# A change to a kernel

A Trainium2 kernel in raw Bass for eight cores. Each change is traced through the code before it is run; then its result is given, and at the end why.

## The inputs

From the reference program:

~~~python
kernel_name = 'mk_prb_d1_jaxref_1024_72dfa4'
~~~

The reference program's inputs, by name, type and shape, before any split over the cores:

~~~text
L0_attn_x: float32 [4, 4096, 1024]
L0_attn_qkv_w: float32 [1024, 3072]
L0_attn_qkv_b: float32 [3072]
L0_attn_rq_w: float32 [1024, 256]
L0_attn_rq_b: float32 [256]
L0_attn_rkv_w: float32 [1024, 512]
L0_attn_rkv_b: float32 [512]
L0_attn_rout_w: float32 [256, 1024]
L0_attn_rout_b: float32 [1024]
L0_attn_out_w: float32 [1024, 1024]
L0_attn_out_b: float32 [1024]
L0_attn_gl_w: float32 [64, 1]
L0_attn_gr_w: float32 [64, 1]
L0_ffn_w_gate: float32 [4096, 1024]
L0_ffn_w_up: float32 [4096, 1024]
L0_ffn_w_down: float32 [1024, 4096]
~~~

## The kernel

This version passes the check below. Parts that the changes do not touch are left out, as marked.

~~~python
import numpy as np
import ml_dtypes
from contextlib import ExitStack
import concourse.bass as bass
import concourse.mybir as mybir
from concourse.bass_utils import run_bass_kernel_spmd
from concourse.alu_op_type import AluOpType as Alu
F32 = mybir.dt.float32
BF16 = mybir.dt.bfloat16
F16 = mybir.dt.float16
I16 = mybir.dt.int16
FP8 = mybir.dt.float8e4
AFT = mybir.ActivationFunctionType
AX = mybir.AxisListType
D = 1024
S = 4096
B = 4
NH = 16
HD = 64
WIN = 128
LD = 256
LH = 4
NLAT = 64
INNER = 4096
T = 2048
NT = 16
NEG = -1.0e9
C_H = 12609024.0
H_OFF = 1536.0
EPS = 1e-5
ARENA0 = 23552
ARENA_CAP = 229376
NXB = 9
def build_nc():
    nc = bass.Bass("TRN2", target_bir_lowering=False)
    def din(name, shape, dt=F32):
        return nc.dram_tensor(name, list(shape), dt, kind="ExternalInput").ap()
# ... lines 38 to 61 left out
    y = nc.dram_tensor("y", [T, D], F32, kind="ExternalOutput").ap()
    xq_scr = nc.dram_tensor("xq_scr", [NT, 128, D], BF16, kind="Internal").ap()
    attn_scr = nc.dram_tensor("attn_scr", [NT, 128, D], F32, kind="Internal").ap()
    def nbytes(shape, dt):
        size = 1 if dt == FP8 else 2 if dt in (BF16, F16) else 4
        return int(np.prod(shape[1:])) * size
    def AT(name, shape, dt, off):
        assert off % 32 == 0, (name, off)
        assert off + nbytes(shape, dt) <= ARENA_CAP - ARENA0, name
        t = nc.alloc_sbuf_tensor_at(name, list(shape), dt, offset=ARENA0 + off)
        return t.ap()
    cursor = [0]
    def NEXT(name, shape, dt):
        off = cursor[0]
        cursor[0] = (off + nbytes(shape, dt) + 31) // 32 * 32
        return AT(name, shape, dt, off)
# ... lines 78 to 105 left out
    XN = NEXT("XN", [128, 17, 8, 128], BF16)
# ... lines 107 to 110 left out
    RVO = NEXT("RVO", [128, 2, D], BF16)
# ... lines 112 to 116 left out
    k_fm = NEXT("k_fm", [128, 3, 8, 128], BF16)
    vext = NEXT("vext", [128, 3, NH, 66], BF16)
    P = NEXT("P", [128, 2, 4, 256], BF16)
    PT = NEXT("PT", [128, 2, 8, 128], BF16)
    lsf = NEXT("lsf", [128, 4, 64], F32)
    lpb = NEXT("lpb", [128, 256], BF16)
    lpT = NEXT("lpT", [128, 2, 128], BF16)
    slabA = NEXT("slabA", [128, 4, 1024], F32)
    ROLL1 = cursor[0]
    AVs = NEXT("AVs", [128, NH, 66], F32)
    rem = NEXT("rem", [128, D], F32)
    m1 = NEXT("m1", [128, D], BF16)
    m2 = NEXT("m2", [128, D], BF16)
    mixT = NEXT("mixT", [128, 8, 128], BF16)
    OB0 = cursor[0]
    obuf = NEXT("obuf", [128, 2, D], F32)
    XR0 = cursor[0]
    xres = NEXT("xres", [128, 2, D], F32)
    smax = NEXT("smax", [128, 2, 4], F32)
    lm = NEXT("lm", [128, 4], F32)
    lr = NEXT("lr", [128, 4], F32)
    rs = NEXT("rs", [128, NH], F32)
    zt = NEXT("zt", [128, NH], F32)
    et = NEXT("et", [128, NH], F32)
    ga = NEXT("ga", [128, NH], F32)
    gb = NEXT("gb", [128, NH], F32)
    rgl = NEXT("rgl", [128, NH], F32)
    bst = NEXT("bst", [128, 5, 2, 6], F32)
    mvv = NEXT("mvv", [128, 2, 5, 2], F32)
    ve = NEXT("ve", [128, 2, 5], F32)
    sd = NEXT("sd", [128, 2, 5], F32)
    r0 = NEXT("r0", [128, 5], F32)
    tt = NEXT("tt", [128, 5], F32)
    rr = NEXT("rr", [128, 2, 5], F32)
    nm = NEXT("nm", [128, 2, 5], F32)
    amx = NEXT("amx", [128, 5], F32)
    amn = NEXT("amn", [128, 5], F32)
    sq = NEXT("sq", [128, 2, 5], F32)
    xb = AT("xb", [128, NXB, D], F32, ROLL0)
    xnb = AT("xnb", [128, 3, D], BF16, ROLL0 + 4096 * NXB)
    assert ROLL0 + 4096 * NXB + 6144 <= ROLL1
    xqt = AT("xqt", [128, 4, D], BF16, XR0)
    wtmp = AT("wtmp", [128, NH, HD], F32, ROLL1)
    rkvw = AT("rkvw", [128, 8, 2 * LD], BF16, OB0)
    CX0 = OB0 - 3 * 2048 - 4096
    Wrout = AT("Wrout", [128, 2, D], BF16, CX0)
    pooled = AT("pooled", [128, D], BF16, CX0 + 4096)
    pooledT = AT("pooledT", [128, 8, 64], BF16, CX0 + 6144)
    rvz = AT("rvz", [128, 2, 2, 64], BF16, CX0 + 8192)
    poolz = AT("poolz", [128, 196], BF16, CX0 + 8192 + 512)
    WD = AT("WD", [128, 32, D], FP8, XN0)
    XQ = AT("XQ", [128, 4, 8, 128], BF16, F0)
    assert F0 + 8192 <= XN0
    F1 = XN0 + 34816
    WG = AT("WG", [128, 8, 8, 512], FP8, F1)
    WU = AT("WU", [128, 8, 8, 512], FP8, F1 + 32768)
    H = AT("H", [128, 3, INNER], F32, F1 + 65536)
# ... lines 174 to 179 left out
    psum = nc.alloc_psum_tensor("psum", [128, 4096], F32).ap()
    pb = [psum[:, 512 * i:512 * i + 512] for i in range(8)]
    pd = psum[:, 2048:3072]
    es = ExitStack()
    def sem(name):
        return es.enter_context(nc.semaphore(name))
    def sem2(name):
        return [sem(name + "0"), sem(name + "1")]
# ... lines 188 to 191 left out
    def stage_start(e, n):
        e.wait_ge(pe_done, n)
        e.wait_ge(act_done, n)
        e.wait_ge(dve_done, n)
        e.wait_ge(pool_done, n)
    def stage_end(e, own):
        e.drain().then_inc(own, 1)
# ... lines 199 to 220 left out
    GROUPS = [list(range(0, 5))] + [list(range(a, a + 4))
                                    for a in range(5, 33, 4)]
    NG = len(GROUPS)
    def x_src(j):
        if j == 0:
            return x_halo[:, :]
        if j <= NT:
            return x_own[128 * (j - 1):128 * j, :]
        return x_other[128 * (j - 17):128 * (j - 16), :]
    def is_own(j):
        return 1 <= j <= NT
    def sp_ln(e):
# ... lines 233 to 235 left out
        for j in range(33):
# ... lines 237 to 248 left out
            if j == 8:
# ... lines 250 to 256 left out
                ]:
                    e.dma_start(out=dst, in_=src).then_inc(const_in, 16)
    def dve_ln(e):
        n = 0
        e.memset(onesf[:, :], 1.0)
        e.memset(wsc[:, :], 0.0).then_inc(ones_ready, 1)
        for g, js in enumerate(GROUPS):
# ... lines 264 to 279 left out
            e.tensor_scalar(out=ve[:, b, 0:m], in0=mvv[:, b, 0:m, 1],
                            scalar1=EPS, scalar2=None,
                            op0=Alu.add).then_inc(ve_ready, 1)
            for k in own:
                e.tensor_scalar(out=xb[:, js[k] % NXB, :],
# ... lines 285 to 299 left out
            e.tensor_scalar(out=tt[:, 0:m], in0=tt[:, 0:m], scalar1=-0.5,
                            scalar2=1.5, op0=Alu.mult,
                            op1=Alu.add).then_inc(ln_step, 1)
            n += 1
            e.wait_ge(ln_step, n)
# ... lines 305 to 313 left out
            if own:
# ... lines 315 to 329 left out
                e.tensor_scalar(out=amn[:, lo:hi], in0=amn[:, lo:hi],
                                scalar1=1e-5, scalar2=None,
                                op0=Alu.max).then_inc(ln_step, 1)
                n += 1
                e.wait_ge(ln_step, n)
# ... lines 335 to 346 left out
        def x_copy(j):
            e.wait_ge(xt_mm, j + 1)
            e.copy(XN[:, j, :, :].rearrange("p a n -> p (a n)"),
                   pb[j % 4].bitcast(BF16)).then_inc(x_evac, 1)
        def xq_copy(i):
            e.wait_ge(xqt_mm, i + 1)
            if i >= 4:
                e.wait_ge(xq_out[i % 4], 16 * (i // 4))
            e.activation(out=xqt[:, i % 4, :], in_=pb[6 + i % 2].bitcast(F16),
                         func=AFT.Copy, bias=-H_OFF).then_inc(xq_evac, 1)
# ... lines 357 to 429 left out
    def pool_ln(e):
        w3 = qkv_w.rearrange("(c p) n -> p c n", p=128)
        for c in (2, 1, 0):
            e.dma_start(out=Wqkv[:, :, 1024 * c:1024 * c + 1024],
                        in_=w3[:, :, 1024 * c:1024 * c + 1024]
                        ).then_inc(wv_in if c == 2 else wq_in, 16)
        e.dma_start(out=rkvw[:, :, :], in_=rkv_w.rearrange(
            "(c p) n -> p c n", p=128)).then_inc(wq_in, 16)
# ... lines 438 to 446 left out
        for r in range(10):
# ... lines 448 to 453 left out
            e.tensor_tensor(
                out=wtmp[:, :, :],
                in0=row.rearrange("p (h d) -> p h d", h=NH),
                in1=glgr[:, 1 if r == 9 else 0, :].unsqueeze(1).broadcast_to(
                    [128, NH, HD]), op=Alu.mult).then_inc(gd_step, 1)
            n += 1
            for w in (32, 16, 8, 4, 2, 1):
                e.wait_ge(gd_step, n)
                out = wtmp[:, :, 0:w] if w > 1 else dst.unsqueeze(2)
                e.tensor_tensor(out=out, in0=wtmp[:, :, 0:w],
                                in1=wtmp[:, :, w:2 * w],
                                op=Alu.add).then_inc(gd_step, 1)
                n += 1
        e.wait_ge(wq_in, 16 * 6)
    init_ready = sem("init_ready")
    ab_in = [sem("ab_in%d" % i) for i in range(4)]
    abs_done = sem("abs_done")
    abs_sum = sem("abs_sum")
    wd_scale = sem("wd_scale")
    wd_round = sem("wd_round")
    wd_clip = sem("wd_clip")
    xr_in = sem2("xr_in")
    pl_evac = sem("pl_evac")
    pl_tr = sem("pl_tr")
    pl_fm = sem("pl_fm")
    lkv_mm = sem("lkv_mm")
    rkz_ready = sem("rkz_ready")
    rvo_mm = sem("rvo_mm")
# ... lines 482 to 490 left out
    rq_evac = sem("rq_evac")
# ... lines 492 to 502 left out
    lstep = sem("lstep")
    lnorm = sem("lnorm")
    lt_mm = sem("lt_mm")
    lt_evac = sem("lt_evac")
    r_mm = sem("r_mm")
    r_evac = sem("r_evac")
    gstep = sem("gstep")
    z_gate = sem("z_gate")
    e_gate = sem("e_gate")
    m1_done = sem("m1_done")
    m2_done = sem("m2_done")
    mt_mm = sem("mt_mm")
    mt_evac = sem("mt_evac")
    o_mm = sem("o_mm")
    o_evac = sem("o_evac")
    o_out = sem2("o_out")
    def s_view(p):
        return psum[:, 1024 * p:1024 * p + 1024].rearrange(
            "p (b h j) -> p h b j", b=2, h=4)
    SPLIT = ([(0, 9)] * 5 + [(4, 5)] * 6 + [(2, 7)] * 3 + [(2, 0)] +
             [(8, 0)] * 2)
    EARLY = 16
    PIECE0 = [sum(a + c for c, a in SPLIT[:t]) for t in range(NT + 2)]
    ABS0 = [sum(a for c, a in SPLIT[:t]) for t in range(NT + 2)]
    CNV0 = [sum(c for c, a in SPLIT[:t]) for t in range(NT + 2)]
    assert ABS0[NT - 1] == 96 and CNV0[NT + 1] == 32 + EARLY
    DOWN_T = 4
    GU_T = 14
    def piece_kind(t, k):
        c = SPLIT[t][0]
        return (False, CNV0[t] + k) if k < c else (True, ABS0[t] + k - c)
    def half_slab(m, sl):
        src = (wd_l, wg_l, wu_l)[m]
        return src[sl // 2, :, 1024 * (sl % 2):1024 * (sl % 2) + 1024]
    def gu_piece(idx):
        nt, q = divmod(idx, 8)
        return half_slab(1 + q // 4, 4 * nt + q % 4)
    def gu_place(idx):
        nt, q = divmod(idx, 8)
        k0 = 2 * (q % 4)
        return (WG, WU)[q // 4][:, nt, k0:k0 + 2, :]
    def slab_ints(buf):
        return buf.bitcast(I16).rearrange(
            "p (n two) -> p n two", two=2)[:, :, 0]
    def sp_attn(e):
        def pieces(t):
            for k in range(sum(SPLIT[t])):
                p = PIECE0[t] + k
                if p >= 4:
                    u = max(u for u in range(NT + 1) if PIECE0[u] <= p - 4)
                    of_abs, n = piece_kind(u, p - 4 - PIECE0[u])
                    if of_abs:
                        e.wait_ge(abs_done, n + 1)
                    elif n < 32:
                        e.wait_ge(wd_clip, n + 1)
                    else:
                        e.wait_ge(slab_clip, n - 31)
                of_abs, n = piece_kind(t, k)
                if of_abs:
                    src = half_slab(n // 32, n % 32)
                elif n < 32:
                    src = half_slab(0, n)
                else:
                    src = gu_piece(n - 32)
                e.dma_start(out=slabA[:, p % 4, :], in_=src
                            ).then_inc(ab_in[p % 4], 16)
        for t in range(NT):
            if t >= 2:
                e.wait_ge(o_evac, 2 * (t - 1))
            e.dma_start(out=xres[:, t % 2, :],
                        in_=x_own[128 * t:128 * t + 128, :]
                        ).then_inc(xr_in[t % 2], 16)
            pieces(t)
        e.wait_ge(rq_evac, NT + 1)
        for t in range(4):
            e.dma_start(out=XQ[:, t, :, :].rearrange("p a n -> p (a n)"),
                        in_=xq_scr[t, :, :]).then_inc(xqf_in[t], 16)
        pieces(NT)
    def pe_attn(e):
        def qk_chunk(bank, col, half, j):
            for oc in range(4):
                c0 = col + 512 * half + 128 * oc
                for kk in range(8):
                    inst = e.matmul(bank[:, 128 * oc:128 * oc + 128],
                                    Wqkv[:, kk, c0:c0 + 128], XN[:, j, kk, :],
                                    start=(kk == 0), stop=(kk == 7))
            return inst
        def v_chunk(bank, half, j):
            c0 = 2048 + 512 * half
            for kk in range(8):
                inst = e.matmul(bank[:, :], XN[:, j, kk, :],
                                Wqkv[:, kk, c0:c0 + 512],
                                start=(kk == 0), stop=(kk == 7))
            return inst
        def vgate_chunk(bank, j):
            for kk in range(8):
                inst = e.matmul(bank[:, 256:272], XN[:, j, kk, :],
                                Wvg[:, kk, :], start=(kk == 0),
                                stop=(kk == 7))
            return inst
        def rq_chunk(bank, j):
            for oc in range(2):
                for kk in range(8):
                    inst = e.matmul(bank[:, 128 * oc:128 * oc + 128],
                                    Wrq[:, kk, 128 * oc:128 * oc + 128],
                                    XN[:, j, kk, :], start=(kk == 0),
                                    stop=(kk == 7))
            return inst
# ... lines 611 to 630 left out
        def p_turn(t, g):
            bank = pb[4].bitcast(BF16)
            for i in range(4):
                for kc in range(2):
                    o = 128 * (2 * i + kc)
                    inst = e.transpose(bank[:, o:o + 128],
                                       P[:, g % 2, i, 128 * kc:128 * kc + 128],
                                       identb[:, :])
            inst.then_inc(t_mm, 1)
        def values(t, g):
            for i in range(4):
                h = 8 * (g // 2) + 2 * i + g % 2
                for kc in range(2):
                    inst = e.matmul(pb[5][:, 66 * i:66 * i + 66],
                                    PT[:, g % 2, 2 * i + kc, :],
                                    vext[:, (t + 1 - kc) % 3, h, :],
                                    start=(kc == 0), stop=(kc == 1))
            inst.then_inc(a_mm, 1)
        def remote(half):
            for pair in range(2):
                inst = e.matmul(pb[6 + half][:, :], lpT[:, pair, :],
                                RVO[:, pair, 512 * half:512 * half + 512],
                                start=(pair == 0), stop=(pair == 1))
            inst.then_inc(r_mm, 1)
# ... lines 655 to 669 left out
        for oc in range(4):
            for kk in range(8):
                inst = e.matmul(pb[5][:, 64 * oc:64 * oc + 64],
                                rkvw[:, kk, 128 * oc:128 * oc + 128],
                                pooledT[:, kk, :], start=(kk == 0),
                                stop=(kk == 7))
        inst.then_inc(lkv_mm, 1)
        e.wait_ge(v_evac, 1)
        vgate_chunk(pb[6], 0).then_inc(rq_mm, 1)
        e.wait_ge(v_evac, 2)
        qk_chunk(pb[7], 1024, 0, 1).then_inc(k_mm, 1)
        e.wait_ge(rq_evac, 1)
        qk_chunk(pb[6], 1024, 1, 1).then_inc(k_mm, 1)
        e.wait_ge(rkz_ready, 1)
# ... lines 684 to 700 left out
        for t in range(NT + 1):
# ... lines 702 to 704 left out
            if now:
# ... lines 706 to 711 left out
                scores(t, 0)
                e.wait_ge(rq_evac, t + 2)
                e.wait_ge(v_evac, 2 * t + 4)
                e.wait_ge(r_evac, 2 * t)
                e.matmul(pb[6][:, 0:256], identb[:, :],
                         latmask_t[:, t, :].unsqueeze(1).broadcast_to(
# ... lines 718 to 741 left out
            if prev:
                e.wait_ge(m1_done, t)
                e.wait_ge(m2_done, t)
                for half in range(2):
                    if half == 0 and nxt:
# ... lines 747 to 749 left out
                    elif half == 0:
                        e.wait_ge(r_evac, 2 * t)
                    elif nxt:
                        e.wait_ge(q_evac, 2 * t + 3)
                    else:
                        e.wait_ge(rq_evac, t + 2)
                    for c in range(4):
                        f = slice(512 * half + 128 * c,
# ... lines 758 to 761 left out
                        inst = e.matmul(dst, m2[:, f], identb[:, :],
                                        start=False, stop=True)
                    inst.then_inc(mt_mm, 1)
            if now:
                e.wait_ge(pt_evac, 4 * t + 2)
# ... lines 767 to 794 left out
            if nxt:
                if prev:
                    e.wait_ge(o_evac, 2 * t - 1)
                else:
                    e.wait_ge(q_evac, 2 * t + 3)
                v_chunk(pb[7], 0, t + 2).then_inc(v_mm, 1)
            if now:
                if prev:
                    e.wait_ge(o_evac, 2 * t)
                else:
                    e.wait_ge(q_evac, 2 * t + 4)
# ... lines 806 to 813 left out
                else:
                    e.wait_ge(o_evac, 2 * t - 1)
                remote(1)
            if nxt:
                e.wait_ge(r_evac, 2 * t + 1)
                v_chunk(pb[6], 1, t + 2).then_inc(v_mm, 1)
            if now:
                e.wait_ge(pt_evac, 4 * t + 4)
                e.wait_ge(a_evac, 4 * t + 3)
                values(t, 3)
                e.wait_ge(r_evac, 2 * t + 2)
                if nxt:
                    rq_chunk(pb[7], t + 2)
# ... lines 827 to 840 left out
    def dve_attn(e):
        def k_copy(bank, half, j):
            e.wait_ge(k_mm, 2 * j + half + 1)
            e.tensor_tensor(
                out=k_fm[:, j % 3, 4 * half:4 * half + 4, :],
                in0=bank.rearrange("p (a n) -> p a n", a=4),
                in1=qkb[:, 8 + 4 * half:12 + 4 * half].unsqueeze(
                    2).broadcast_to([128, 4, 128]),
                op=Alu.add).then_inc(k_evac, 1)
        def q_copy(bank, half, t):
            e.wait_ge(q_mm, 2 * t + half + 1)
            e.scalar_tensor_tensor(
                out=q_fm[:, t % 2, 4 * half:4 * half + 4, :],
                in0=bank.rearrange("p (a n) -> p a n", a=4), scalar=0.125,
                in1=qkb[:, 4 * half:4 * half + 4].unsqueeze(
                    2).broadcast_to([128, 4, 128]),
                op0=Alu.mult, op1=Alu.add).then_inc(q_evac, 1)
        def v_copy(bank, half, j):
            e.wait_ge(v_mm, 2 * j + half + 1)
            sl = slice(512 * half, 512 * half + 512)
            e.tensor_tensor(
                out=vext[:, j % 3, 8 * half:8 * half + 8, 0:64],
                in0=bank.rearrange("p (h d) -> p h d", h=8),
                in1=vb[:, sl].rearrange("p (h d) -> p h d", h=8),
                op=Alu.add).then_inc(v_evac, 1)
        def rq_copy(bank, n, j, q, g):
            e.wait_ge(rq_mm, n + 1)
# ... lines 868 to 881 left out
            if q:
                last = e.scalar_tensor_tensor(
                    out=rq_fm[:, :, :],
                    in0=bank[:, 0:256].rearrange("p (a n) -> p a n", a=2),
                    scalar=0.125, in1=rqb[:, :].unsqueeze(2).broadcast_to(
                        [128, 2, 128]), op0=Alu.mult, op1=Alu.add)
            last.then_inc(rq_evac, 1)
            if w:
                e.wait_ge(rq_evac, n + 1)
                e.reciprocal(out=wsc[:, w[0]:w[1]],
                             in_=wsc[:, 3 + w[0]:3 + w[1]]
                             ).then_inc(wd_scale, 1)
        def row_max(t, g):
            e.wait_ge(s_mm, 2 * t + g // 2 + 1)
            e.tensor_reduce(out=smax[:, g % 2, :], in_=s_view(g % 2),
                            axis=AX.XY, op=Alu.max,
                            negate=True).then_inc(mx_done, 1)
        def pt_copy(t, g):
            e.wait_ge(t_mm, 4 * t + g + 1)
            if 4 * t + g >= 2:
                e.wait_ge(a_mm, 4 * t + g - 1)
            e.tensor_copy(PT[:, g % 2, :, :].rearrange("p a n -> p (a n)"),
                          pb[4].bitcast(BF16)).then_inc(pt_evac, 1)
# ... lines 905 to 908 left out
        for half in range(2):
# ... lines 910 to 921 left out
        v_copy(pb[7], 1, 0)
        e.wait_ge(lkv_mm, 1)
        for oc in range(2):
            for p in range(2):
# ... lines 926 to 930 left out
                inst = e.tensor_scalar(
                    out=rvz[rows, oc, p, :],
                    in0=pb[5][rows, 128 + 64 * oc:192 + 64 * oc],
                    scalar1=rkvb[rows, 2 + oc:3 + oc], scalar2=None,
                    op0=Alu.add)
        inst.then_inc(rkz_ready, 1)
        rq_copy(pb[6], 0, 0, False, False)
# ... lines 938 to 940 left out
        q_copy(pb[6], 1, 0)
        v_copy(pb[7], 0, 1)
        v_copy(pb[6], 1, 1)
        rq_copy(pb[7], 1, 1, True, False)
        e.wait_ge(rvo_ready, 1)
        for pair in range(2):
            if pair:
                e.wait_ge(rvo_step, 3)
            e.tensor_tensor(
                out=obuf[:, 0, :].rearrange("p (h d) -> p h d", h=NH),
                in0=RVO[:, pair, :].rearrange("p (h d) -> p h d", h=NH),
                in1=glgr[:, 1, :].unsqueeze(1).broadcast_to([128, NH, HD]),
                op=Alu.mult).then_inc(rvo_step, 1)
            e.wait_ge(rvo_step, 3 * pair + 1)
            e.tensor_reduce(
                out=zt[:, :],
                in_=obuf[:, 0, :].rearrange("p (h d) -> p h d", h=NH),
                axis=AX.X, op=Alu.add).then_inc(rvo_step, 1)
            e.wait_ge(rvo_step, 3 * pair + 2)
            e.tensor_copy(RVOg[:, pair, :], zt[:, :]).then_inc(rvo_step, 1)
        def o_copy(half, k):
            e.wait_ge(o_mm, 2 * k + half + 1)
            sl = slice(512 * half, 512 * half + 512)
            e.tensor_tensor(out=obuf[:, k % 2, sl], in0=pb[7 - half][:, :],
                            in1=xres[:, k % 2, sl],
                            op=Alu.add).then_inc(o_evac, 1)
        def r_copy(half, t):
            e.wait_ge(r_mm, 2 * t + half + 1)
            sl = slice(512 * half, 512 * half + 512)
            e.tensor_tensor(out=rem[:, sl], in0=pb[6 + half][:, :],
                            in1=routb[:, sl], op=Alu.add).then_inc(r_evac, 1)
        def clips(t, k0, k1):
            for k in range(k0, min(k1, SPLIT[t][0])):
                n = CNV0[t] + k
                p = PIECE0[t] + k
                if n < 32:
                    e.wait_ge(rq_mm, n // 2 + 1)
                    e.wait_ge(wd_round, n + 1)
                    dst = WD[:, n, :]
                    ints = slab_ints(slabA[:, p % 4, :])
                else:
                    e.wait_ge(v_mm, 2 * NT + 2)
                    e.wait_ge(slab_round, n - 31)
                    dst = gu_place(n - 32)
                    ints = slab_ints(slabA[:, p % 4, :]).rearrange(
                        "p (a n) -> p a n", a=2)
                e.tensor_scalar(out=dst, in0=ints, scalar1=1.0, scalar2=-1.0,
                                op0=Alu.min, op1=Alu.max, saturate=False
                                ).then_inc(wd_clip if n < 32 else slab_clip, 1)
        gs = 0
        for t in range(NT + 1):
            now = t < NT
            nxt = t + 1 < NT
            prev = t >= 1
            if t == DOWN_T:
                e.wait_ge(abs_done, 32)
# ... lines 997 to 1003 left out
            if prev:
                e.wait_ge(a_evac, 4 * t)
                e.reciprocal(out=rs[:, :],
                             in_=AVs[:, :, 64]).then_inc(gstep, 1)
                gs += 1
                e.wait_ge(gstep, gs)
# ... lines 1010 to 1019 left out
                e.tensor_tensor(out=zt[:, :], in0=zt[:, :], in1=rgl[:, :],
                                op=Alu.add).then_inc(z_gate, 1)
            if now:
                row_max(t, 0)
            if prev:
                e.wait_ge(e_gate, t)
                e.tensor_scalar(out=et[:, :], in0=et[:, :], scalar1=1.0,
                                scalar2=None, op0=Alu.add).then_inc(gstep, 1)
                gs += 1
                e.wait_ge(gstep, gs)
                e.reciprocal(out=zt[:, :], in_=et[:, :]).then_inc(gstep, 1)
                gs += 1
                e.wait_ge(gstep, gs)
                e.tensor_scalar(out=gb[:, :], in0=zt[:, :], scalar1=-1.0,
                                scalar2=1.0, op0=Alu.mult, op1=Alu.add)
                e.tensor_tensor(out=ga[:, :], in0=zt[:, :], in1=rs[:, :],
                                op=Alu.mult).then_inc(gstep, 1)
                gs += 1
            if now:
                e.wait_ge(ls_mm, t + 1)
                lsc = pb[6][:, 0:256].rearrange("p (h l) -> p h l", h=4)
                e.tensor_reduce(out=lm[:, :], in_=lsc, axis=AX.X,
                                op=Alu.max).then_inc(lmx_done, 1)
                e.wait_ge(lmx_done, t + 1)
                e.tensor_tensor(out=lsf[:, :, :], in0=lsc,
                                in1=lm[:, :].unsqueeze(2).broadcast_to(
                                    [128, 4, 64]),
                                op=Alu.subtract).then_inc(lsub, 1)
                row_max(t, 1)
            if nxt:
                k_copy(pb[7], 0, t + 2)
            if prev:
                e.wait_ge(gstep, gs)
                if t >= 2:
                    e.wait_ge(mt_mm, 2 * (t - 1))
                e.tensor_tensor(
                    out=m1[:, :].rearrange("p (h d) -> p h d", h=NH),
                    in0=AVs[:, :, 0:64], in1=ga[:, :].unsqueeze(
                        2).broadcast_to([128, NH, HD]),
                    op=Alu.mult).then_inc(m1_done, 1)
            if now:
                pt_copy(t, 0)
            if prev:
                e.tensor_tensor(
                    out=m2[:, :].rearrange("p (h d) -> p h d", h=NH),
                    in0=rem[:, :].rearrange("p (h d) -> p h d", h=NH),
                    in1=gb[:, :].unsqueeze(2).broadcast_to([128, NH, HD]),
                    op=Alu.mult).then_inc(m2_done, 1)
            if nxt:
                k_copy(pb[6], 1, t + 2)
                q_copy(pb[7], 0, t + 1)
            if now:
                pt_copy(t, 1)
                e.wait_ge(lexp, t + 1)
                e.reduce_sum(lr[:, :], lsf[:, :, :],
                             axis=AX.X).then_inc(lstep, 1)
                e.wait_ge(lstep, 2 * t + 1)
# ... lines 1077 to 1092 left out
                e.wait_ge(lt_mm, t + 1)
                if prev:
                    e.wait_ge(rq_mm, t + 2)
                e.tensor_copy(lpT[:, :, :].rearrange("p a n -> p (a n)"),
                              pb[4].bitcast(BF16)[:, 0:256]
                              ).then_inc(lt_evac, 1)
            if nxt:
                q_copy(pb[6], 1, t + 1)
            if prev:
                k = t - 1
                e.wait_ge(xr_in[k % 2], 16 * (k // 2 + 1))
                if k >= 2:
                    e.wait_ge(o_out[k % 2], 16 * (k // 2))
                if not now:
                    clips(t, 0, 2)
                o_copy(0, k)
                if now:
                    clips(t, 0, 2)
                o_copy(1, k)
            if not now:
                clips(t, 2, 8)
            if now:
                pt_copy(t, 2)
                clips(t, 2, 3)
            if nxt:
                v_copy(pb[7], 0, t + 2)
            if now:
                r_copy(0, t)
                clips(t, 3, 4)
                pt_copy(t, 3)
                r_copy(1, t)
                clips(t, 4, 6)
            if nxt:
                v_copy(pb[6], 1, t + 2)
            if now:
                rq_copy(pb[7], t + 2, t + 2 if nxt else None, nxt, True)
                clips(t, 6, 8)
        e.tensor_scalar(out=gsc[:, :], in0=sxr[:, :], scalar1=wsc[:, 4:5],
                        scalar2=None, op0=Alu.mult)
        e.tensor_scalar(out=usc[:, :], in0=sxr[:, :], scalar1=wsc[:, 5:6],
                        scalar2=None, op0=Alu.mult)
    def act_attn(e):
        def pieces(t, k0, k1):
            for k in range(k0, min(k1, sum(SPLIT[t]))):
                p = PIECE0[t] + k
                buf = slabA[:, p % 4, :]
                of_abs, n = piece_kind(t, k)
                e.wait_ge(ab_in[p % 4], 16 * (p // 4 + 1))
                if of_abs:
                    e.activation(out=buf, in_=buf, func=AFT.Abs,
                                 accum_out=absS[:, n:n + 1]
                                 ).then_inc(abs_done, 1)
                elif n < 32:
                    e.wait_ge(wd_scale, 1)
                    e.activation(out=slab_ints(buf), in_=buf, func=AFT.Copy,
                                 scale=wsc[:, 0:1]).then_inc(wd_round, 1)
                else:
                    m = 1 + (n % 8) // 4
                    e.wait_ge(wd_scale, 2)
                    e.activation(out=slab_ints(buf), in_=buf, func=AFT.Copy,
                                 scale=wsc[:, m:m + 1]).then_inc(slab_round, 1)
        def exps(t, g):
            n = 4 * t + g
            e.wait_ge(mx_done, n + 1)
            if n >= 2:
                e.wait_ge(t_mm, n - 1)
            for i in range(4):
                inst = e.activation(
                    out=P[:, g % 2, i, :].rearrange("p (b j) -> p b j", b=2),
                    in_=s_view(g % 2)[:, i, :, :], func=AFT.Exp,
                    bias=smax[:, g % 2, i:i + 1], scale=1.0)
            inst.then_inc(ex_done, 1)
        def values_copy(t, g):
            e.wait_ge(a_mm, 4 * t + g + 1)
            if g == 0 and t >= 1:
                e.wait_ge(m1_done, t)
            h0 = 8 * (g // 2) + g % 2
            e.copy(AVs[:, h0:h0 + 7:2, :],
                   pb[5][:, 0:264].rearrange("p (i c) -> p i c", i=4)
                   ).then_inc(a_evac, 1)
# ... lines 1173 to 1177 left out
        for t in range(NT + 1):
# ... lines 1179 to 1192 left out
            if prev:
                for half in range(2):
                    e.wait_ge(mt_mm, 2 * t - 1 + half)
                    if half == 0 and t >= 2:
                        e.wait_ge(o_mm, 2 * (t - 1))
# ... lines 1198 to 1200 left out
            if now:
                values_copy(t, 1)
                exps(t, 2)
                exps(t, 3)
                pieces(t, 2, 5)
                values_copy(t, 2)
                pieces(t, 5, 6)
                values_copy(t, 3)
                pieces(t, 6, 9)
        pieces(NT, 0, 8)
    def pool_attn(e):
        for s in range(3):
            e.memset(vext[:, s, :, 64:65], 1.0)
        e.memset(rkz[:, :, :, :], 0.0)
        e.memset(rvz[:, :, :, :], 0.0).then_inc(init_ready, 1)
        for k in range(NT):
            e.wait_ge(o_evac, 2 * k + 2)
            e.dma_start(out=attn_scr[k, :, :],
                        in_=obuf[:, k % 2, :]).then_inc(o_out[k % 2], 16)
    GRP = 3
    slab_in = [sem("slab_in%d" % i) for i in range(8)]
    slab_round = sem("slab_round")
    slab_clip = sem("slab_clip")
    xqf_in = [sem("xqf_in%d" % i) for i in range(4)]
    ht_mm = sem("ht_mm")
    ht_evac = sem("ht_evac")
    g_mm = sem("g_mm")
    u_mm = sem("u_mm")
# ... lines 1229 to 1240 left out
    def gu_no(t, nt):
        return GRP * nt + t if t < GRP else 8 * t + nt
    def ht_no(t, g):
        return 4 * t + g
    def sp_ffn(e):
        e.wait_ge(o_out[0], 16 * 8)
        e.wait_ge(o_out[1], 16 * 8)
        e.dma_start(out=outb[:, :], in_=outb_in[:, :]).then_inc(outb_ready, 16)
        for idx in range(EARLY, 64):
# ... lines 1250 to 1267 left out
        def round_slab(idx):
            n = idx - EARLY
            m = 1 + (idx % 8) // 4
            buf = slab[:, n % 8, :]
            e.wait_ge(slab_in[n % 8], 16 * (n // 8 + 1))
            e.activation(out=slab_ints(buf), in_=buf, func=AFT.Copy,
                         scale=wsc[:, m:m + 1]).then_inc(slab_round, 1)
        def silu(t, nt):
            i = gu_no(t, nt)
            e.wait_ge(g_mm, i + 1)
            if i >= 2:
                e.wait_ge(h_ready, i - 1)
            e.activation(out=sg_sb[:, i % 2, :], in_=pb[i % 2][:, :],
                         func=AFT.Silu,
                         scale=gsc[:, t:t + 1]).then_inc(silu_ready, 1)
        def round_h(t):
            e.wait_ge(hs_ready, t + 1)
            for g in range(4):
                hp = H[:, t % 3, 1024 * g:1024 * g + 1024]
                e.activation(out=hp, in_=hp, func=AFT.Copy,
                             scale=sh_t[:, t % 4:t % 4 + 1],
                             bias=C_H).then_inc(hround, 1)
# ... lines 1290 to 1303 left out
    def dve_ffn(e):
        def clip_slab(idx):
            e.wait_ge(slab_round, idx + 1)
            e.tensor_scalar(
                out=gu_place(idx),
                in0=slab_ints(slab[:, (idx - EARLY) % 8, :]).rearrange(
                    "p (a n) -> p a n", a=2), scalar1=1.0, scalar2=-1.0,
                op0=Alu.min, op1=Alu.max, saturate=False
                ).then_inc(slab_clip, 1)
        def evac_h(t, g):
            n = ht_no(t, g)
            e.wait_ge(ht_mm, n + 1)
            if g == 0 and t >= 2:
                e.wait_ge(d_mm, t - 1)
            e.tensor_scalar(
                out=xh[:, t % 2, 8 * g:8 * g + 8, :].rearrange(
                    "p a n -> p (a n)"),
                in0=pb[6 + n % 2].bitcast(F16), scalar1=H_OFF, scalar2=None,
                op0=Alu.subtract).then_inc(ht_evac, 1)
        def gated(t, nt):
            i = gu_no(t, nt)
            hp = H[:, t % 3, 512 * nt:512 * nt + 512]
            e.wait_ge(silu_ready, i + 1)
            e.wait_ge(u_mm, i + 1)
            e.scalar_tensor_tensor(
                out=hp, in0=pb[2 + i % 2][:, :], scalar=usc[:, t:t + 1],
                in1=sg_sb[:, i % 2, :], op0=Alu.mult,
                op1=Alu.mult).then_inc(h_ready, 1)
            e.wait_ge(h_ready, i + 1)
            e.reduce_max(hmax[:, 8 * t + nt:8 * t + nt + 1], hp, axis=AX.X,
                         apply_absolute_value=True).then_inc(hmax_ready, 1)
        def scales(t):
# ... lines 1336 to 1339 left out
            e.tensor_scalar(out=t1[:, :], in0=am[:, :], scalar1=1e-5,
                            scalar2=None, op0=Alu.max).then_inc(hs_step, 1)
            e.wait_ge(hs_step, 3 * t + 2)
            e.reciprocal(out=t3[:, :], in_=t1[:, :]).then_inc(hs_step, 1)
# ... lines 1344 to 1350 left out
        def final(k):
            e.wait_ge(d_mm, k + 1)
            e.wait_ge(fin_bias, k + 1)
            if k >= 2:
                e.wait_ge(y_out[k % 2], 16 * (k // 2))
            e.scalar_tensor_tensor(
                out=yb[:, k % 2, :], in0=pd[:, :],
                scalar=dsc_t[:, k % 4:k % 4 + 1], in1=atl[:, k % 2, :],
                op0=Alu.mult, op1=Alu.add).then_inc(fin_done, 1)
        for nt in range(8):
            for t in range(GRP):
# ... lines 1362 to 1409 left out
        def down(k):
            e.wait_ge(ht_evac, ht_no(k, 3) + 1)
            if k >= 1:
                e.wait_ge(fin_done, k)
            for kc in range(32):
                e.matmul(pd[:, 0:512], xh[:, k % 2, kc, :], WD[:, kc, 0:512],
                         start=(kc == 0), stop=(kc == 31))
                inst = e.matmul(pd[:, 512:1024], xh[:, k % 2, kc, :],
                                WD[:, kc, 512:1024],
                                start=(kc == 0), stop=(kc == 31))
            inst.then_inc(d_mm, 1)
# ... lines 1421 to 1440 left out
    def pool_ffn(e):
        e.wait_ge(outb_ready, 16)
        for k in range(NT):
            e.wait_ge(fin_in[k % 2], 16 * (k // 2 + 1))
            e.tensor_tensor(out=atl[:, k % 2, :], in0=atl[:, k % 2, :],
                            in1=outb[:, :], op=Alu.add).then_inc(fin_bias, 1)
            e.wait_ge(fin_done, k + 1)
            e.dma_start(out=y[128 * k:128 * k + 128, :],
                        in_=yb[:, k % 2, :]).then_inc(y_out[k % 2], 16)
        e.wait_ge(y_out[0], 16 * 8)
        e.wait_ge(y_out[1], 16 * 8)
    def sync_program(e):
        sp_ln(e)
        stage_start(e, 1)
        sp_attn(e)
        stage_start(e, 2)
        sp_ffn(e)
    def vector_program(e):
        dve_ln(e)
        stage_end(e, dve_done)
        stage_start(e, 1)
        dve_attn(e)
        stage_end(e, dve_done)
        stage_start(e, 2)
        dve_ffn(e)
    def scalar_program(e):
        act_ln(e)
        stage_end(e, act_done)
        stage_start(e, 1)
        act_attn(e)
        stage_end(e, act_done)
        stage_start(e, 2)
        act_ffn(e)
    def tensor_program(e):
        pe_ln(e)
        stage_end(e, pe_done)
        stage_start(e, 1)
        pe_attn(e)
        stage_end(e, pe_done)
        pe_ffn(e)
    def gpsimd_program(e):
        pool_ln(e)
        stage_end(e, pool_done)
        stage_start(e, 1)
        pool_attn(e)
        stage_end(e, pool_done)
        stage_start(e, 2)
        pool_ffn(e)
# ... lines 1489 to 1500 left out
    before = np.where(c >= r, 0.0, NEG)
# ... lines 1502 to 1536 left out
    def gate_up_slabs(m):
        t = m.T.reshape(2, 4, 128, 8, 512).transpose(3, 0, 2, 1, 4)
        return np.ascontiguousarray(t).reshape(16, 128, 2048)
# ... lines 1540 to 1544 left out
    def rows(b):
        return np.ascontiguousarray(np.broadcast_to(b, (128, b.size)))
    def columns(b):
        return np.ascontiguousarray(b.reshape(-1, 128).T)
# ... lines 1549 to 1564 left out
    for core in range(8):
# ... lines 1566 to 1581 left out
def kernel(**inputs):
    in_maps = _build_inputs(inputs)
    if _nc_cache[0] is None:
        _nc_cache[0] = build_nc()
    nc = _nc_cache[0]
    res = run_bass_kernel_spmd(nc, in_maps, core_ids=list(range(8)))
    out = np.empty((B, S, D), np.float32)
    for core in range(8):
        b, h = core // 2, core % 2
        out[b, 2048 * h:2048 * h + 2048] = res.results[core]["y"]
    return out
~~~

## The check

Each version is built for the chip and then run in the instruction-level simulator with its race detector on. The run must end, and the outputs must be finite and agree with the reference within bounds. A version can fail by a data race, a semaphore race, a deadlock, NaN or inf, wrong values, a read of memory that it has not written, or a refusal by the build. The simulator fills memory that was never written with NaN and refuses most reads of bytes that still belong to an earlier tile.

## Change 1, to the kernel above

~~~diff
--- before.py
+++ after.py
@@ -129,7 +129,7 @@
     m2 = NEXT("m2", [128, D], BF16)
     mixT = NEXT("mixT", [128, 8, 128], BF16)
     OB0 = cursor[0]
-    obuf = NEXT("obuf", [128, 2, D], F32)
+    slabB = NEXT("slabB", [128, 2, 1024], F32)
     XR0 = cursor[0]
     xres = NEXT("xres", [128, 2, D], F32)
     smax = NEXT("smax", [128, 2, 4], F32)
@@ -152,6 +152,7 @@
     amx = NEXT("amx", [128, 5], F32)
     amn = NEXT("amn", [128, 5], F32)
     sq = NEXT("sq", [128, 2, 5], F32)
+    slabC = NEXT("slabC", [128, 1024], F32)
     xb = AT("xb", [128, NXB, D], F32, ROLL0)
     xnb = AT("xnb", [128, 3, D], BF16, ROLL0 + 4096 * NXB)
     assert ROLL0 + 4096 * NXB + 6144 <= ROLL1
@@ -466,7 +467,7 @@
                 n += 1
         e.wait_ge(wq_in, 16 * 6)
     init_ready = sem("init_ready")
-    ab_in = [sem("ab_in%d" % i) for i in range(4)]
+    ab_in = [sem("ab_in%d" % i) for i in range(7)]
     abs_done = sem("abs_done")
     abs_sum = sem("abs_sum")
     wd_scale = sem("wd_scale")
@@ -509,6 +510,7 @@
     gstep = sem("gstep")
     z_gate = sem("z_gate")
     e_gate = sem("e_gate")
+    gb_ready = sem("gb_ready")
     m1_done = sem("m1_done")
     m2_done = sem("m2_done")
     mt_mm = sem("mt_mm")
@@ -528,6 +530,11 @@
     assert ABS0[NT - 1] == 96 and CNV0[NT + 1] == 32 + EARLY
     DOWN_T = 4
     GU_T = 14
+    NSL = 7
+    def piece_buf(p):
+        b = p % NSL
+        return (slabA[:, b, :] if b < 4 else slabB[:, b - 4, :] if b < 6
+                else slabC[:, :])
     def piece_kind(t, k):
         c = SPLIT[t][0]
         return (False, CNV0[t] + k) if k < c else (True, ABS0[t] + k - c)
@@ -545,12 +552,14 @@
         return buf.bitcast(I16).rearrange(
             "p (n two) -> p n two", two=2)[:, :, 0]
     def sp_attn(e):
-        def pieces(t):
-            for k in range(sum(SPLIT[t])):
+        def pieces(t, k0, k1):
+            for k in range(k0, min(k1, sum(SPLIT[t]))):
                 p = PIECE0[t] + k
-                if p >= 4:
-                    u = max(u for u in range(NT + 1) if PIECE0[u] <= p - 4)
-                    of_abs, n = piece_kind(u, p - 4 - PIECE0[u])
+                if p == 4:
+                    e.wait_ge(lkv_mm, 1)
+                if p >= NSL:
+                    u = max(u for u in range(NT + 1) if PIECE0[u] <= p - NSL)
+                    of_abs, n = piece_kind(u, p - NSL - PIECE0[u])
                     if of_abs:
                         e.wait_ge(abs_done, n + 1)
                     elif n < 32:
@@ -564,20 +573,21 @@
                     src = half_slab(0, n)
                 else:
                     src = gu_piece(n - 32)
-                e.dma_start(out=slabA[:, p % 4, :], in_=src
-                            ).then_inc(ab_in[p % 4], 16)
+                e.dma_start(out=piece_buf(p), in_=src
+                            ).then_inc(ab_in[p % NSL], 16)
         for t in range(NT):
+            pieces(t, 0, 4)
             if t >= 2:
-                e.wait_ge(o_evac, 2 * (t - 1))
+                e.wait_ge(o_out[t % 2], 16 * (t // 2))
             e.dma_start(out=xres[:, t % 2, :],
                         in_=x_own[128 * t:128 * t + 128, :]
                         ).then_inc(xr_in[t % 2], 16)
-            pieces(t)
-        e.wait_ge(rq_evac, NT + 1)
+            pieces(t, 4, 9)
+        e.wait_ge(rq_evac, NT + 2)
         for t in range(4):
             e.dma_start(out=XQ[:, t, :, :].rearrange("p a n -> p (a n)"),
                         in_=xq_scr[t, :, :]).then_inc(xqf_in[t], 16)
-        pieces(NT)
+        pieces(NT, 0, 8)
     def pe_attn(e):
         def qk_chunk(bank, col, half, j):
             for oc in range(4):
@@ -947,26 +957,28 @@
             if pair:
                 e.wait_ge(rvo_step, 3)
             e.tensor_tensor(
-                out=obuf[:, 0, :].rearrange("p (h d) -> p h d", h=NH),
+                out=AVs[:, :, 0:64],
                 in0=RVO[:, pair, :].rearrange("p (h d) -> p h d", h=NH),
                 in1=glgr[:, 1, :].unsqueeze(1).broadcast_to([128, NH, HD]),
                 op=Alu.mult).then_inc(rvo_step, 1)
             e.wait_ge(rvo_step, 3 * pair + 1)
             e.tensor_reduce(
                 out=zt[:, :],
-                in_=obuf[:, 0, :].rearrange("p (h d) -> p h d", h=NH),
+                in_=AVs[:, :, 0:64],
                 axis=AX.X, op=Alu.add).then_inc(rvo_step, 1)
             e.wait_ge(rvo_step, 3 * pair + 2)
             e.tensor_copy(RVOg[:, pair, :], zt[:, :]).then_inc(rvo_step, 1)
         def o_copy(half, k):
             e.wait_ge(o_mm, 2 * k + half + 1)
             sl = slice(512 * half, 512 * half + 512)
-            e.tensor_tensor(out=obuf[:, k % 2, sl], in0=pb[7 - half][:, :],
+            e.tensor_tensor(out=xres[:, k % 2, sl], in0=pb[7 - half][:, :],
                             in1=xres[:, k % 2, sl],
                             op=Alu.add).then_inc(o_evac, 1)
         def r_copy(half, t):
             e.wait_ge(r_mm, 2 * t + half + 1)
             sl = slice(512 * half, 512 * half + 512)
+            if half == 0 and t >= 1:
+                e.wait_ge(m2_done, t)
             e.tensor_tensor(out=rem[:, sl], in0=pb[6 + half][:, :],
                             in1=routb[:, sl], op=Alu.add).then_inc(r_evac, 1)
         def clips(t, k0, k1):
@@ -977,12 +989,12 @@
                     e.wait_ge(rq_mm, n // 2 + 1)
                     e.wait_ge(wd_round, n + 1)
                     dst = WD[:, n, :]
-                    ints = slab_ints(slabA[:, p % 4, :])
+                    ints = slab_ints(piece_buf(p))
                 else:
                     e.wait_ge(v_mm, 2 * NT + 2)
                     e.wait_ge(slab_round, n - 31)
                     dst = gu_place(n - 32)
-                    ints = slab_ints(slabA[:, p % 4, :]).rearrange(
+                    ints = slab_ints(piece_buf(p)).rearrange(
                         "p (a n) -> p a n", a=2)
                 e.tensor_scalar(out=dst, in0=ints, scalar1=1.0, scalar2=-1.0,
                                 op0=Alu.min, op1=Alu.max, saturate=False
@@ -1030,8 +1042,11 @@
                 e.reciprocal(out=zt[:, :], in_=et[:, :]).then_inc(gstep, 1)
                 gs += 1
                 e.wait_ge(gstep, gs)
+                if t >= 2:
+                    e.wait_ge(m2_done, t - 1)
                 e.tensor_scalar(out=gb[:, :], in0=zt[:, :], scalar1=-1.0,
-                                scalar2=1.0, op0=Alu.mult, op1=Alu.add)
+                                scalar2=1.0, op0=Alu.mult,
+                                op1=Alu.add).then_inc(gb_ready, 1)
                 e.tensor_tensor(out=ga[:, :], in0=zt[:, :], in1=rs[:, :],
                                 op=Alu.mult).then_inc(gstep, 1)
                 gs += 1
@@ -1059,12 +1074,6 @@
                     op=Alu.mult).then_inc(m1_done, 1)
             if now:
                 pt_copy(t, 0)
-            if prev:
-                e.tensor_tensor(
-                    out=m2[:, :].rearrange("p (h d) -> p h d", h=NH),
-                    in0=rem[:, :].rearrange("p (h d) -> p h d", h=NH),
-                    in1=gb[:, :].unsqueeze(2).broadcast_to([128, NH, HD]),
-                    op=Alu.mult).then_inc(m2_done, 1)
             if nxt:
                 k_copy(pb[6], 1, t + 2)
                 q_copy(pb[7], 0, t + 1)
@@ -1101,13 +1110,8 @@
             if prev:
                 k = t - 1
                 e.wait_ge(xr_in[k % 2], 16 * (k // 2 + 1))
-                if k >= 2:
-                    e.wait_ge(o_out[k % 2], 16 * (k // 2))
-                if not now:
-                    clips(t, 0, 2)
+                clips(t, 0, 2)
                 o_copy(0, k)
-                if now:
-                    clips(t, 0, 2)
                 o_copy(1, k)
             if not now:
                 clips(t, 2, 8)
@@ -1135,9 +1139,9 @@
         def pieces(t, k0, k1):
             for k in range(k0, min(k1, sum(SPLIT[t]))):
                 p = PIECE0[t] + k
-                buf = slabA[:, p % 4, :]
+                buf = piece_buf(p)
                 of_abs, n = piece_kind(t, k)
-                e.wait_ge(ab_in[p % 4], 16 * (p // 4 + 1))
+                e.wait_ge(ab_in[p % NSL], 16 * (p // NSL + 1))
                 if of_abs:
                     e.activation(out=buf, in_=buf, func=AFT.Abs,
                                  accum_out=absS[:, n:n + 1]
@@ -1214,9 +1218,18 @@
         e.memset(rkz[:, :, :, :], 0.0)
         e.memset(rvz[:, :, :, :], 0.0).then_inc(init_ready, 1)
         for k in range(NT):
+            e.wait_ge(r_evac, 2 * k + 2)
+            e.wait_ge(gb_ready, k + 1)
+            if k >= 1:
+                e.wait_ge(mt_mm, 2 * k)
+            e.tensor_tensor(
+                out=m2[:, :].rearrange("p (h d) -> p h d", h=NH),
+                in0=rem[:, :].rearrange("p (h d) -> p h d", h=NH),
+                in1=gb[:, :].unsqueeze(2).broadcast_to([128, NH, HD]),
+                op=Alu.mult).then_inc(m2_done, 1)
             e.wait_ge(o_evac, 2 * k + 2)
             e.dma_start(out=attn_scr[k, :, :],
-                        in_=obuf[:, k % 2, :]).then_inc(o_out[k % 2], 16)
+                        in_=xres[:, k % 2, :]).then_inc(o_out[k % 2], 16)
     GRP = 3
     slab_in = [sem("slab_in%d" % i) for i in range(8)]
     slab_round = sem("slab_round")
~~~

### Trace

1. Hunks in order.
 - `obuf` becomes `slabB` [128, 2, 1024] F32 at OB0.
 - `slabC` (4096 B) is added after `sq`.
 - `ab_in` grows from 4 to 7 semaphores, and `gb_ready` is new.
 - `NSL` and `piece_buf` are new.
 - SP `pieces` takes a range, waits `lkv_mm` at p == 4, and frees a slot by p - 7. The `xres` load waits `o_out` in place of `o_evac`. The `rq_evac` target goes from 17 to 18.
 - The RVOg scratch moves from `obuf` to `AVs`.
 - `o_copy` writes `xres` in place, and `r_copy` gains an `m2_done` wait.
 - `clips` and the ACT `pieces` use `piece_buf`.
 - The `gb` write gains an `m2_done` wait and a `gb_ready` increment.
 - The `m2` product leaves DVE for Pool.
 - The `o_out` wait leaves DVE, and `clips(t, 0, 2)` always precedes `o_copy(0, k)`.
 - Pool stores `xres`.

2. Layout. `slabB` is 2*1024*4 = 8192 B, the size of `obuf`, so XR0 and later offsets stay. `slabC` follows the last `NEXT` tile shown, so it moves nothing. Its end is checked by `assert off + nbytes(shape, dt) <= ARENA_CAP - ARENA0`. The total cannot be formed because declarations are left out. Growth is 4 KiB.

3. Does a piece overwrite `rkvw`, which is 8*512*2 = 8192 B at OB0, exactly `slabB`? Pieces 4 and 5 are the first in `slabB`. SP waits `lkv_mm` at p == 4, and PE attaches that increment to the last matmul reading `rkvw`. The Trainium skill's TensorE page says matmuls complete in program order, so all 32 reads are over. Piece 6 goes to `slabC`, which needs no such wait. Closed.

4. Ring counts. Piece p waits for the consumer of p - 7.
 - p = 7 (t 0, k 7): piece 0 is abs n = 0, so the wait is `abs_done` 1. ACT waits `ab_in[0]` at 16*(7//7+1) = 32.
 - p = 52 (t 5, k 7): piece 45 is t 5, k 0, convert n = 0, so `wd_clip` 1.
 - p = 143 (last): piece 136 is t 16, k 0, n = 40, so `slab_clip` 9.
 Only one load per slot is outstanding, so no `ab_in` wait can be met by a mixture of two DMAs.

5. Can the ring deadlock? At t = 5 ACT wants k = 7 and 8, whose loads need clips (5,0) and (5,1). DVE runs these before `o_copy(0, 4)` and needs `wd_round` from ACT's first two pieces. The call for those two is in left-out lines; printed calls begin at `pieces(t, 2, 5)`. Before the change the same two clips preceded `o_copy(1, k)`, so only `o_copy(0, k)` now comes later. The printed ACT waits (`mt_mm`, `o_mm` 2(t-1), `mx_done`, `t_mm`, `a_mm`) before `pieces(t, 2, 5)` show no need of that copy. At t = 15, k = 7 is p = 135 and waits piece 128, clip (15,0), also early. No cycle in the printed lines.

6. `xres` reuse. The load for t = 2 waits `o_out[0]` at 16, the store of k = 0. For t = 15 it waits `o_out[1]` at 16*7 = 112, seven stores k = 1..13. The store follows `o_evac` 2k+2, so both in-place writes are done. The next store on that parity needs the new load first, so `o_out` counts cannot mix. DVE still waits `xr_in[k % 2]` before adding. The dropped DVE `o_out` wait is carried by SP's wait and `xr_in`.

7. Does SP's `o_out` wait stall what feeds it? At loop t it needs store t-2, hence DVE's `o_copy(1, t-2)` in iteration t-1. Pieces up to (t-1, 8) are already issued by then. Piece (t,3) waits (t-1,5) in a nine-piece tile, which ACT reaches in iteration t-1, or at t = 15 piece (13,7), reached earlier. Nothing in iteration t-1 needs pieces (t,4..). Closed.

8. `rq_evac` 18: `rq_copy` runs with n = 0, 1, then t + 2 for t = 0..15, giving 18 increments. The last is in iteration 15, before `clips(t, 6, 8)`. SP has by then issued all of t = 15, so the target is reachable.

9. `AVs` as scratch. It occupies ROLL1 onward; `wtmp` there belongs to the ended first stage. Pair 1 writes after `rvo_step` 3, and each reduce is waited before its copy. ACT's first `values_copy` waits `a_mm` 1, needing `PT` from DVE's `pt_copy(0, 0)`, issued after the waited reduce. Write-after-read is ordered.

10. `m2` on Pool reads `rem` and `gb` F32 in SBUF and writes BF16 in SBUF, with no PSUM operand; of the memory spaces the Trainium skill bars GpSimd only from PSUM, so its operands are legal in that respect.
 - k = 0: `r_evac` 2, `gb_ready` 1.
 - k = 8: `r_evac` 18, `gb_ready` 9, `mt_mm` 16, which is PE's last read of tile 7's `m2`.
 - k = 15: 32, 16, 30, all reachable.
 `m2` lies over `pooledT` (CX0 is the start of `rem`, plus 6144). `r_evac` 2 follows `r_mm`, which follows the `lkv` reads on PE.

11. Are `rem` and `gb` overwritten early? `r_copy(0, t)` waits `m2_done` t, which covers tile t-1; `r_copy(1, t)` follows on the same queue. `gb` at t waits `m2_done` t-1, tile t-2. Pool at k = t-1 needs `gb_ready` t, set earlier in DVE iteration t, and its preceding store needs `o_evac` 2t-2 from iteration t-1. No cycle.

12. The old DVE `m2` also told PE that `pt_copy(t, 0)` was over. PE's `mt` block still waits `m1_done` t, which follows `row_max(t, 1)`, both `lsc` reads and `k_copy(pb[7])`. Half 1 waits `q_evac` 2t+3, or `rq_evac` at the end. Half 0's wait for `nxt` is left out. `pb[4]` has its own `pt_evac` counts, one printed as 4t + 2.

13. After the stage, the last stores read `xres` rather than `obuf`. `sp_ffn` waits both `o_out` at 128. FFN tiles declared in left-out lines may share those bytes and be written by engines that do not wait `o_out`; their offsets are not printed, so no fault follows.

14. Weighing: no printed access is unordered, and every new count is reachable. Residual risks are the 4 KiB of `slabC` and the unseen FFN overlay of `xres`. The riskiest new access is Pool's read of `rem` against the next `r_copy`, closed by `e.wait_ge(m2_done, t)`. The forecast is a pass.

Verdict before the run: it passes the check (chance of passing: 81 in 100).

### Result

The version passed the check. It also gave the right result on a Trainium2 chip.

## Why change 1 passed

A near version failed with a data race:

~~~text
RaceCondition: Single-core race (core 0)
READ(routb_65) without proper synchronization with prior op WRITE(XQ_126) that updates xqf_in3 to 16, but this READ only waited on xqf_in3 >= 0. The prior op is SDMA packets on HWDGE queue of SP (qSPDynamicHW) engines 0,1,2,3,4,5,6,7,8,9,10,11,12,13,14,15 (#216 on engine 0).
Prior Instruction I-544 :  SP DMACopy out=[dt.bfloat16@XQ_126_set+3072:[[4096, 128], [1, 1024]]] in=[dt.bfloat16@xq_scr_set+393216:[[1024, 128], [1, 1024]]] queue=qSPDynamicHW mode=Copy oob_is_err=True cce_op=AluOpType.bypass single_packet=False ant_dge_precooked=True  update:S[xqf_in3]+=16
[cut]
~~~

From that version to this one:

~~~diff
--- before.py
+++ after.py
@@ -584,5 +584,5 @@
                         ).then_inc(xr_in[t % 2], 16)
             pieces(t, 4, 9)
-        e.wait_ge(rq_evac, NT + 1)
+        e.wait_ge(rq_evac, NT + 2)
         for t in range(4):
             e.dma_start(out=XQ[:, t, :, :].rearrange("p a n -> p (a n)"),
~~~

The place most easily broken is the early load of `XQ`. It is placed at `F0` over earlier tiles, and the near run's message shows `routb`, which the second stage still reads, among them. `r_copy` reads `routb` through tile 15.

`rq_evac` gains one count each for n = 0, n = 1 and n = t + 2. Count 17 (`NT + 1`) therefore arrives in iteration 14, before `r_copy(0, 15)` and `r_copy(1, 15)`. Count 18 (`NT + 2`) comes from `rq_copy` in iteration 15, which DVE issues after both. The Trainium skill's PSUM page calls VectorE's queue strict FIFO. PE also waits `r_evac` 32 at that point.

The old kernel passed with 17, and its four-slot ring helped. Piece 135 waited for piece 131, clip (15,3), `slab_clip` 4, and DVE runs that after `r_copy(0, 15)`. That clip comes before `r_copy(1, 15)`, so the old ring ordered only the first-half read of `routb`; why the second-half read did not race there is not shown by the printed lines. With seven slots piece 135 waits only for piece 128, clip (15,0), `slab_clip` 1, which comes before `r_copy(0, 15)`.

The near version kept 17. The simulator reported `READ(routb_65)` against `WRITE(XQ_126)`, I-544, the t = 3 load. The reader is likely `r_copy(0, 15)`; the message does not name it, and `routb`'s offset is not printed. The one differing line restores the order.

The trace in hindsight. The forecast was right, but step 8 tested `rq_evac` 18 only for being reachable and missed what it protects: `routb` under `XQ`. Step 5 had the decisive number, piece 135 now waiting for piece 128, yet used it only against deadlock. The other ordering steps hold: the ring in 4, `xres` in 6, `m2` in 10, `rem` and `gb` in 11. Steps 5, 12 and 13 rested partly on left-out lines. The pass settles for this version the `slabC` space doubt of step 2 and the overlay doubt of step 13.

To carry over. When a buffer ring is deepened, recompute which older consumer each load now waits for, and check whether a later load on the same queue had relied on the old wait to protect another tile at its address.
